# A change to a kernel

A Trainium2 kernel in raw Bass. Each change is traced through the code before it is run; then its result is given, and at the end why.

## The inputs

From the reference program:

~~~python
kernel_name = 'mk_adaln_d1_jaxref_r8_09cd5b'
_drawn_inputs = setup_inputs
def setup_inputs(seed: int=0):
    np.random.seed(seed)
    _w = jnp.asarray
    def _L0_attn_setup():
        import jax, jax.numpy as jnp
        import numpy as np
        D = 128
        key = jax.random.key(seed)
        ks = jax.random.split(key, 7)
        s = 1.0 / np.sqrt(D)
        return {'x': jax.random.normal(ks[0], (4, 256, D), dtype=jnp.float32), 'Wq': jax.random.uniform(ks[1], (D, D), jnp.float32, -s, s), 'bq': jax.random.uniform(ks[2], (D,), jnp.float32, -s, s), 'Wk': jax.random.uniform(ks[3], (D, D), jnp.float32, -s, s), 'bk': jax.random.uniform(ks[4], (D,), jnp.float32, -s, s), 'Wv': jax.random.uniform(ks[5], (D, D), jnp.float32, -s, s), 'bv': jax.random.uniform(ks[6], (D,), jnp.float32, -s, s)}
    _L0_attn_in = _L0_attn_setup()
    def _L0_ffn_setup():
        import jax, jax.numpy as jnp
        import numpy as np
        EMBED_DIM = 128
        HIDDEN_DIM = 512
        NUM_EXPERTS = 8
        TOP_K = 2
        key = jax.random.key(seed)
        ks = jax.random.split(key, 4)
        std1 = float(np.sqrt(2.0 / EMBED_DIM))
        std2 = float(np.sqrt(2.0 / HIDDEN_DIM))
        x = jax.random.normal(ks[0], (1, 256, EMBED_DIM), dtype=jnp.float32)
        w_router = jax.random.normal(ks[1], (EMBED_DIM, NUM_EXPERTS), dtype=jnp.float32) * 0.02
        w1 = jax.random.normal(ks[2], (NUM_EXPERTS, EMBED_DIM, HIDDEN_DIM), dtype=jnp.float32) * std1
        b1 = jnp.zeros((NUM_EXPERTS, HIDDEN_DIM), dtype=jnp.float32)
        w2 = jax.random.normal(ks[3], (NUM_EXPERTS, HIDDEN_DIM, EMBED_DIM), dtype=jnp.float32) * std2
        b2 = jnp.zeros((NUM_EXPERTS, EMBED_DIM), dtype=jnp.float32)
        return {'x': x, 'w_router': w_router, 'w1': w1, 'b1': b1, 'w2': w2, 'b2': b2}
    _L0_ffn_in = _L0_ffn_setup()
    _L0_c = _w((lambda *s: np.random.randn(*s).astype(np.float32) * 0.05)(4, 128))
    _L0_wmod = _w((lambda *s: np.random.randn(*s).astype(np.float32) * 0.05)(128, 6 * 128) * 128 ** (-0.5))
    _d = {'L0_attn_x': _L0_attn_in['x'], 'L0_attn_Wq': _L0_attn_in['Wq'], 'L0_attn_bq': _L0_attn_in['bq'], 'L0_attn_Wk': _L0_attn_in['Wk'], 'L0_attn_bk': _L0_attn_in['bk'], 'L0_attn_Wv': _L0_attn_in['Wv'], 'L0_attn_bv': _L0_attn_in['bv'], 'L0_ffn_w_router': _L0_ffn_in['w_router'], 'L0_ffn_w1': _L0_ffn_in['w1'], 'L0_ffn_b1': _L0_ffn_in['b1'], 'L0_ffn_w2': _L0_ffn_in['w2'], 'L0_ffn_b2': _L0_ffn_in['b2'], 'L0_c': _L0_c, 'L0_wmod': _L0_wmod}
    _x0 = _d['L0_attn_x']
    _d['L0_attn_x'] = jax.random.normal(jax.random.fold_in(jax.random.key(seed), 1), (4, 1024, 128), dtype=_x0.dtype)
    del _x0
    return _d
def setup_inputs(seed=0):
    import zlib
    import numpy as np
    out = dict(_drawn_inputs(seed))
    spreads = {'L0_ffn_b1': (0.0, 0.8), 'L0_ffn_b2': (0.0, 0.8)}
    factors = {'L0_attn_bq': 3.924, 'L0_attn_bk': 8.0, 'L0_attn_bv': 3.66}
    for name, (base, spread) in spreads.items():
        noise = np.random.default_rng([zlib.crc32(name.encode()), seed]).standard_normal(out[name].shape)
        drawn = base * np.exp(spread * noise) if base else spread * noise
        out[name] = jnp.asarray(drawn.astype(out[name].dtype))
    for name, factor in factors.items():
        out[name] = (out[name] * factor).astype(out[name].dtype)
    return out
~~~

## The kernel

This version passes the check below. Parts that the changes do not touch are left out, as marked.

~~~python
from contextlib import ExitStack
import concourse.bass as bass
from concourse import mybir
ALU = mybir.AluOpType
ACT = mybir.ActivationFunctionType
AX = mybir.AxisListType
F32 = mybir.dt.float32
F32R = mybir.dt.float32r
I32 = mybir.dt.int32
U32 = mybir.dt.uint32
P = 128
D = 128
B = 4
SEQ = 1024
TPB = SEQ // P
NT = B * TPB
GQ = 4
NG = NT // GQ
# ... lines 19 to 23 left out
HT = NT // HALVES
TILES = (HT * P * TOPK + E * (P - 1)) // P
ROW = D + 2
PAIRS = NT * P * TOPK
NSLOT = HALVES * TILES * P
# ... lines 29 to 41 stand in the diff
YBUF = 16
YSEM = 4
YRUN = YBUF // YSEM
ALL_TILES = HALVES * TILES
CHUNK = 4
NCHUNK = NT // CHUNK
CHOICE_AFTER = {NG // 2 - 1: 1, NG - 3: 1, NG - 2: 1, NG - 1: 1}
POOL_GROUPS = NG // 2 + 1
ROUTE1 = STEPS - NT - 2
SCATTERS = HT * TOPK
SCATTER0 = {ROUTE0 + 2 + n: m for n, m in enumerate((3, 3, 4, 4, 5, 5, 4, 4))}
SCATTER1 = ROUTE1 + 2
SCATTER1_TILES = TILES - 4 - SCATTER1
def rounds_of(i, where):
    if i > NT:
        return TAIL.get(i, (None, None))["ab".index(where)]
    if (i, where) in MOVED:
        return MOVED[i, where]
    if (i, where) in MODS:
        return ("M", MODS[i, where], 0)
    r = (ROUNDS_A if where == "a" else ROUNDS_B).get(i % TPB)
    if r is None:
        return None
    kind, n = r
    if kind == "P":
        b = i // TPB + (0 if n == 7 else 1)
        return ("P", b, n) if 1 <= b < B else None
    first = i - G_STEP[n]
    return ("G", first // GQ, n) if first >= 0 and first % GQ == 0 else None
def logits_step(g):
    return [i for i in range(STEPS) for w in "ab" if rounds_of(i, w) == ("G", g, 2)][0]
def ln1_of(i):
    if i < 2:
# ... lines 75 to 84 stand in the diff
        order += [r for r in (rounds_of(i, "a"), rounds_of(i, "b")) if r]
    return order + [("R", 1, 0)]
def schedule():
    order = [("attend", i) for i in range(NT + 2)]
    order += [("tile", -2), ("tile", -1), ("attend", NT + 2), ("tile", 0), ("tile", 1), ("attend", NT + 3)]
    for i in range(NT + 4, STEPS):
        order += [("tile", i - NT - 2), ("attend", i)]
    for t in range(ROUTE1, ALL_TILES + 1):
        order.append(("tile", t))
        for stage in {0: (0,), 1: (1, 2), 2: (3,)}.get(t - ROUTE1, ()):
            order.append(("route", stage))
        n, rest = divmod((t - TILES - 15) * 2, 3)
# ... lines 97 to 100 left out
    for a in range(HT, NT, CHUNK):
        order += [("weigh", (a, CHUNK)), ("combine", (a, CHUNK))]
    return order
def build(nc, x, Wq, bq, Wk, bk, Wv, bv, w_router, w1, b1, w2, b2, c, wmod, out):
    NTH = {r: n for n, r in enumerate(all_rounds())}
    ORDER = schedule()
    with ExitStack() as ctx:
        def sb(name, shape, dt=F32):
            return ctx.enter_context(nc.sbuf_tensor(name, shape, dt))
        def sem(name):
            return ctx.enter_context(nc.semaphore(name))
        ps_s = ctx.enter_context(nc.psum_tensor("ps_s", [P, 2, SEQ], F32))
        ps_t = ctx.enter_context(nc.psum_tensor("ps_t", [P, TPB, P], F32))
        ps_o = ctx.enter_context(nc.psum_tensor("ps_o", [P, GQ * P], F32))
        ps_m = ctx.enter_context(nc.psum_tensor("ps_m", [P, GQ * P], F32))
        ident = sb("ident", [P, P])
        before = sb("before", [P, P])
# ... lines 118 to 123 left out
        x_sb = sb("x_sb", [P, NT, D])
        wT_hi = sb("wT_hi", [P, 2, D], F32R)
        wT_lo = sb("wT_lo", [P, 2, D], F32R)
        b_cols = sb("b_cols", [P, 2])
        bv_bc = sb("bv_bc", [P, D])
# ... lines 129 to 141 stand in the diff
        rstd1 = sb("rstd1", [P, TPB])
        rstd2 = sb("rstd2", [P, GQ])
        h_f = sb("h_f", [P, 2, GQ * P])
        h_hi = sb("h_hi", [P, SEQ], F32R)
# ... lines 146 to 150 left out
        v_sb = sb("v_sb", [P, 2, TPB, D])
        nmax = sb("nmax", [P, NT])
        rsum = sb("rsum", [P, NT])
        rinv = sb("rinv", [P, NT])
        probs = sb("probs", [P, 2, SEQ])
        pT = sb("pT", [P, 2, TPB, GQ * P])
        early = pT[:, 1].rearrange("p a b -> p (a b)")
# ... lines 158 to 164 stand in the diff
        r_sub = sb("r_sub", [P, GQ, E])
        r_exp = sb("r_exp", [P, GQ, E])
        r_sum = sb("r_sum", [P, GQ])
        r_inv = sb("r_inv", [P, GQ])
        r_prob = sb("r_prob", [P, GQ, E])
        top_w = sb("top_w", [P, NT, 8])
# ... lines 171 to 197 left out
        yy = pT[:, 1].rearrange("p a b -> p (a b)").rearrange("p (n t kd) -> p n t kd", n=4, t=CHUNK)
        y_sb = sb("y_sb", [P, YBUF, D])
        sgn_b = y_sb[:, 0:B]
        wvT = y_sb[:, B]
# ... lines 202 to 204 left out
        slots_dram = nc.dram_tensor("slots", (NSLOT, ROW), F32, kind="Internal").ap()
        y_dram = nc.dram_tensor("pairs", (PAIRS + NSLOT, D), F32, kind="Internal").ap()
        S = {n: sem(n) for n in (
            "ident_ready w_loaded x_loaded c_loaded qkv_bias_loaded router_loaded c_rep_ready wmod_loaded "
            "w1_loaded w2_loaded bias_loaded "
# ... lines 210 to 216 stand in the diff
            "y_mm y_ready dst_ready y_out_0 y_out_1 y_out_2 y_out_3 y_in_0 y_in_1 y_in_2 y_in_3 "
            "weighed gated combined out_done").split()}
        def s(name):
            return S[name]
# ... lines 221 to 227 left out
        def ps_y(t):
            return ps_t[:, t % 2 * 4]
        def bank_of(r):
            kind, who, n = r
            if kind != "P" or who or n == 0:
                return ps_m[:]
            if n <= 4:
                return ps_s[:, (n - 1) // 2, (n - 1) % 2 * 512:(n - 1) % 2 * 512 + 512]
            return {5: ps_t[:, 4:8].rearrange("p a b -> p (a b)"), 6: ps_o[:],
                    7: ps_t[:, 0:4].rearrange("p a b -> p (a b)")}[n]
# ... lines 238 to 241 left out
        def _(sp):
            for b in range(B):
                sp.dma_start(x_sb[:, b * TPB:(b + 1) * TPB], x_t[:, b * TPB:(b + 1) * TPB]).then_inc(s("x_loaded"), 16)
                if b == 0:
                    for h, w in enumerate((Wq, Wk, Wv)):
                        sp.dma_start(w_raw[:, h], w).then_inc(s("w_loaded"), 16)
                    sp.dma_start(wmod_sb, wmod.rearrange("k (j f) -> k j f", j=6)).then_inc(s("wmod_loaded"), 16)
                    sp.dma_start(b_cols[:, 0:1], bq.rearrange("(d o) -> d o", o=1)).then_inc(s("qkv_bias_loaded"), 16)
                    sp.dma_start(b_cols[:, 1:2], bk.rearrange("(d o) -> d o", o=1)).then_inc(s("qkv_bias_loaded"), 16)
                    sp.dma_start(bv_bc[:], bv.rearrange("(o d) -> o d", o=1).to_broadcast([P, D])).then_inc(s("qkv_bias_loaded"), 16)
# ... lines 252 to 255 left out
            sp.dma_start(slots_dram.rearrange("(p t) r -> p t r", p=P),
                         blank[:].rearrange("p (o r) -> p o r", o=1).to_broadcast([P, ALL_TILES, ROW])).then_inc(s("slots_blank"), 16)
            sp.dma_start(w1_sb[:], w1.rearrange("e k h -> k e h")).then_inc(s("w1_loaded"), 16)
            sp.dma_start(b2_bc[:], b2.rearrange("(o e) d -> o (e d)", o=1).to_broadcast([P, E * D])).then_inc(s("bias_loaded"), 16)
# ... lines 260 to 267 left out
            def load_pairs(half):
# ... lines 269 to 271 left out
                for n in range(4):
                    if half:
                        sp.wait_ge(s("combined"), CHUNK * (n + 1))
                    else:
                        sp.wait_ge(s("pv_part"), NT)
                    a = half * HT + n * CHUNK
                    sp.dma_start(yy[:, n], y_pairs[:, a:a + CHUNK]).then_inc(s(f"y_in_{n}"), 16)
            def store(n):
                sp.wait_ge(s("combined"), CHUNK * (n + 1) if n < NCHUNK // HALVES else HT + n + 1 - NCHUNK // HALVES)
                sp.dma_start(out_t[:, n * CHUNK:(n + 1) * CHUNK], x_sb[:, n * CHUNK:(n + 1) * CHUNK]).then_inc(s("out_done"), 16)
# ... lines 282 to 295 left out
        def _(pool):
            chain = [0]
            def link(ins):
                chain[0] += 1
                ins.then_inc(s("pool_chain"), 1)
                pool.wait_ge(s("pool_chain"), chain[0])
            nc.gpsimd.memset(ident[:], 0.0).then_inc(s("pool_chain"), 1)
# ... lines 303 to 307 left out
            nc.gpsimd.affine_select(out=ident[:], in_=ident[:], compare_op=ALU.not_equal, fill=1.0, base=0,
# ... lines 309 to 317 left out
            nc.gpsimd.iota(h2[:, :, D:D + 1], [[TOPK * P, NT], [1, 1]], base=0, channel_multiplier=TOPK, **f)
# ... lines 319 to 327 left out
            def rstd2_of(g):
                pool.wait_ge(s("var2_ready"), g + 1)
                power(rstd2[:], var2[:]).then_inc(s("rstd2_ready"), 1)
            def modulate(g):
# ... lines 332 to 339 stand in the diff
                nc.gpsimd.tensor_tensor(h_lo[:, n * 512:(n + 1) * 512], h_f[:, n], h_hi[:, n * 512:(n + 1) * 512].bitcast(F32),
                                        ALU.subtract).then_inc(s("h_lo_ready"), 1)
            def scatter(half, a, n):
                for m in range(a, min(a + n, SCATTERS)):
# ... lines 344 to 347 left out
                    t, k = divmod(m, TOPK)
                    nc.gpsimd.indirect_dma_start(
                        out=slots_dram, out_offset=bass.IndirectOffsetOnAxis(ap=slot_i[:, half, k, t:t + 1], axis=0),
                        in_=h2[:, half * HT + t], in_offset=None).then_inc(s(f"scattered_{half}"), 16)
# ... lines 352 to 369 stand in the diff
                nc.gpsimd.indirect_dma_start(
                    out=y_dram, out_offset=bass.IndirectOffsetOnAxis(ap=dst_i[:, u, 0:1], axis=0),
                    in_=y_sb[:, u], in_offset=None).then_inc(s(f"y_out_{u // YRUN}"), 16)
# ... lines 373 to 377 left out
            for what, n in ORDER:
                if what == "attend":
                    attend(n)
                if what == "combine" and n[1] == CHUNK:
                    a = n[0]
                    pool.wait_ge(s("gated"), (a - HT) // CHUNK + 1)
                    yc = yy[:, a // CHUNK % 4]
                    nc.gpsimd.tensor_tensor(x_sb[:, a:a + CHUNK], x_sb[:, a:a + CHUNK], yc[:, :, 0:D], ALU.add).then_inc(s("combined"), 1)
# ... lines 386 to 396 left out
        def _(act):
            act.dma_start(cT[:], c.rearrange("b k -> k b"), allow_slow_non_contiguous=True).then_inc(s("c_loaded"), 16)
            act.wait_ge(s("c_loaded"), 16)
            nc.scalar.activation(c_exp[:], cT[:], ACT.Exp, scale=-1.0).then_inc(s("c_exp_ready"), 1)
            act.wait_ge(s("wT_mm"), 1)
            nc.scalar.activation(wvT, ps_o[:, 2 * D:3 * D], ACT.Copy)
            nc.scalar.activation(wT_hi[:].rearrange("p a b -> p (a b)"), ps_o[:, 0:2 * D], ACT.Copy).then_inc(s("wT_hi_ready"), 1)
            def round_of(r):
                kind, who, n = r
                if kind == "P" and n < 2:
                    act.wait_ge(s("m_freed"), NTH[r] + 1)
                    if who >= 1:
                        act.wait_ge(s("m_filled"), NTH[("P", who - 1, 7)] + 1)
                    nc.scalar.activation(h_hi[:, n * 512:(n + 1) * 512], h_f[:, n], ACT.Copy).then_inc(s("h_hi_ready"), 1)
                if kind == "P" and 2 <= n < 6:
                    act.wait_ge(s("m_filled"), NTH[r] + 1)
                    if who == 0 and n == 2:
                        act.wait_ge(s("qkv_bias_loaded"), 48)
                    t_hi = (q_hi, k_hi)[(n - 2) // 2]
                    col = (n % 2) * 512
                    nc.scalar.activation(t_hi[:, who % 2, col:col + 512], bank_of(r), ACT.Identity,
# ... lines 418 to 433 stand in the diff
                if i < NT:
                    act.wait_ge(s("max_ready"), i + 1)
                    if i >= 2:
# ... lines 437 to 446 stand in the diff
                    j = i - 1
                    act.wait_ge(s("turned"), j + 1)
                    if j // GQ >= 2 and j % GQ == 0:
                        act.wait_ge(s("pv_part"), 4 * (j // GQ - 1))
                    q = j % GQ
                    nc.scalar.activation(pT[:, j // GQ % 2, :, q * P:(q + 1) * P], ps_t[:], ACT.Copy).then_inc(s("copied"), 1)
                for where in "ab":
                    r = rounds_of(i, where)
                    if r and r[0] == "G" and r[2] == 2:
# ... lines 456 to 469 left out
            def weigh(a, n):
# ... lines 471 to 473 left out
                for t in range(a, a + n):
                    for k in range(TOPK):
                        y = yy[:, c % 4, t % CHUNK, k * D:(k + 1) * D]
                        if k == 0 or n == 1:
                            ins = nc.scalar.activation(y, y, ACT.Copy, scale=top_w[:, t, k:k + 1])
# ... lines 479 to 489 left out
        def _(dve):
            chain = [0]
            def link(ins):
                chain[0] += 1
                ins.then_inc(s("dve_chain"), 1)
                dve.wait_ge(s("dve_chain"), chain[0])
            def ln1_stats(b, n):
# ... lines 497 to 499 left out
                for t in range(GQ):
                    ins = nc.vector.bn_stats(stats[:, t], x_sb[:, b * TPB + a + t])
                link(ins)
                for t in range(GQ):
                    ins = nc.vector.bn_aggr(mv1[:, a + t], stats[:, t])
                link(ins)
                nc.vector.tensor_scalar(var1[:, a:a + GQ], mv1[:, a:a + GQ, 1], EPS, None, ALU.add).then_inc(s("var1_ready"), 1)
            def ln1_rows(b, n):
                dve.wait_ge(s("rstd1_ready"), 2 * b + n + 1)
                for t in range(n * GQ, (n + 1) * GQ):
                    ins = nc.vector.tensor_scalar(h2[:, b * TPB + t, 0:D], x_sb[:, b * TPB + t], mv1[:, t, 0:1], rstd1[:, t:t + 1],
                                                  ALU.subtract, ALU.mult)
                ins.then_inc(s("z1_ready"), 1)
            def ln2_rows(g):
                dve.wait_ge(s("rstd2_ready"), g + 1)
# ... lines 515 to 528 stand in the diff
                link(nc.vector.tensor_scalar(g, g, 0.25, None, ALU.max))
                nc.vector.scalar_tensor_tensor(g, sgn, -1.0, g, ALU.add, ALU.mult).then_inc(s("mod_ready"), 1)
            ln1_stats(0, 0)
            dve.wait_ge(s("c_exp_ready"), 1)
            link(nc.vector.tensor_scalar(c_exp[:], c_exp[:], 1.0, None, ALU.add))
            link(nc.vector.reciprocal(c_exp[:], c_exp[:]))
            nc.vector.tensor_tensor(c_silu[:], c_exp[:], cT[:], ALU.mult).then_inc(s("c_silu_ready"), 1)
            ln1_stats(0, 1)
# ... lines 537 to 546 stand in the diff
                    dve.wait_ge(s("m_filled"), NTH[r] + 1)
                    if who >= 1:
                        dve.wait_ge(s("h_lo_ready"), 2 * who + n - 1)
                    nc.vector.tensor_scalar(h_f[:, n], bank_of(r), mod_a[:, 1, who:who + 1], mod_a[:, 0, who:who + 1],
                                            ALU.mult, ALU.add).then_inc(s("m_freed"), 1)
                if kind == "P" and 2 <= n < 6:
                    if who == 0 and n == 2:
                        dve.wait_ge(s("qkv_bias_loaded"), 48)
                    dve.wait_ge(s("qk_hi"), 4 * who + n - 1)
# ... lines 556 to 558 left out
                    nc.vector.scalar_tensor_tensor(t_lo[:, who % 2, col:col + 512], bank_of(r), b_cols[:, w:w + 1],
                                                   t_hi[:, who % 2, col:col + 512].bitcast(F32),
                                                   ALU.add, ALU.subtract).then_inc(s("m_freed"), 1)
                if kind == "P" and n >= 6:
                    dve.wait_ge(s("m_filled"), NTH[r] + 1)
                    a = (n - 6) * GQ
                    nc.vector.tensor_tensor(v_sb[:, who % 2, a:a + GQ], bank_of(r).rearrange("p (a b) -> p a b", a=GQ),
                                            bv_bc[:].rearrange("p (o d) -> p o d", o=1).to_broadcast([P, GQ, D]),
                                            ALU.add).then_inc(s("m_freed"), 1)
                if kind == "R":
                    dve.wait_ge(s("m_filled"), NTH[r] + 1)
                    m = ps_m[:, 0:2 * HT * E].rearrange("p (w t e) -> p w t e", w=2, e=E)
# ... lines 571 to 601 stand in the diff
                nc.vector.tensor_tensor(r_sub[:], lg, r_max[:].rearrange("p (t o) -> p t o", o=1).to_broadcast([P, GQ, E]),
                                        ALU.subtract).then_inc(s("choice_sub"), 1)
            def choose_end(g):
                a, h = g * GQ, g * GQ % HT
                dve.wait_ge(s("choice_exp"), g + 1)
                link(nc.vector.tensor_reduce(r_sum[:], r_exp[:], AX.X, ALU.add))
                link(nc.vector.reciprocal(r_inv[:], r_sum[:]))
                link(nc.vector.tensor_tensor(r_prob[:], r_exp[:], r_inv[:].rearrange("p (t o) -> p t o", o=1).to_broadcast([P, GQ, E]),
                                             ALU.mult))
# ... lines 611 to 618 left out
                nc.vector.tensor_copy(h2[:, a:a + GQ, D + 1], f[:, :, 1])
                for k in range(TOPK):
                    ins = nc.vector.tensor_tensor(hot[:, k, h:h + GQ], iota_e[:].rearrange("p (o e) -> p o e", o=1).to_broadcast([P, GQ, E]),
                                                  f[:, :, k:k + 1].to_broadcast([P, GQ, E]), ALU.is_equal)
                link(ins)
                nc.vector.tensor_tensor(hot2[:, h:h + GQ], hot[:, 0, h:h + GQ], hot[:, 1, h:h + GQ], ALU.add).then_inc(s("choice_made"), 1)
            def route(half, stage):
                if stage == 0:
                    link(nc.vector.tensor_tensor_scan(upto[:].rearrange("p e t -> p (e t)"), keep[:].rearrange("p e t -> p (e t)"),
                                                      totals[:].rearrange("p e t -> p (e t)"), 0.0, ALU.mult, ALU.add))
                    link(nc.vector.tensor_tensor(cmp_n[:], upto[:, :, HT - 1:HT].to_broadcast([P, E, THR]),
                                            thr[:].rearrange("p (o j) -> p o j", o=1).to_broadcast([P, E, THR]), ALU.is_gt))
                    link(nc.vector.tensor_tensor(upto[:], upto[:], totals[:], ALU.subtract))
                    link(nc.vector.tensor_reduce(n_tiles[:], cmp_n[:], AX.X, ALU.add))
                    link(nc.vector.tensor_tensor_scan(end_t[:], ones[:, 0:E], n_tiles[:], 0.0, ALU.mult, ALU.add))
                    link(nc.vector.tensor_tensor(base_e[:], end_t[:], n_tiles[:], ALU.subtract))
                if stage == 1:
                    link(nc.vector.tensor_scalar(base_e[:], base_e[:], float(P), float(half * TILES * P), ALU.mult, ALU.add))
                    link(nc.vector.tensor_tensor(pos[:], pos[:],
                                                 upto[:].rearrange("p e t -> p t e"), ALU.add))
                    link(nc.vector.tensor_tensor(pos[:], pos[:], base_e[:].rearrange("p (o e) -> p o e", o=1).to_broadcast([P, HT, E]), ALU.add))
                if stage == 2:
                    for k in range(TOPK):
                        ins = nc.vector.tensor_tensor(pos_k[:, k], pos[:], hot[:, k], ALU.mult)
                    link(ins)
                    link(nc.vector.tensor_reduce(slot_f[:], pos_k[:], AX.X, ALU.add))
                    nc.vector.tensor_copy(slot_i[:, half], slot_f[:]).then_inc(s("route_slots"), 1)
                if stage == 3:
                    link(nc.vector.tensor_tensor(cmp_t[:], iota_t[:].rearrange("p (t o) -> p t o", o=1).to_broadcast([P, TILES, E]),
                                                 end_t[:].rearrange("p (o e) -> p o e", o=1).to_broadcast([P, TILES, E]), ALU.is_ge))
                    te = tile_e[:, half * TILES:(half + 1) * TILES]
                    link(nc.vector.tensor_reduce(te, cmp_t[:], AX.X, ALU.add))
                    link(nc.vector.tensor_scalar(te, te, float(E - 1), None, ALU.min))
                    nc.vector.tensor_copy(tile_i[:, half * TILES:(half + 1) * TILES], te).then_inc(s("route_tiles"), 1)
                    dve.wait_ge(s("route_tiles"), half + 1)
            def choices(i):
                for g in range(NG):
# ... lines 656 to 661 stand in the diff
                if i == ROUTE0 + 1:
                    choices(i)
                if rounds_of(i, "a"):
# ... lines 665 to 670 stand in the diff
                    route(0, 2)
                if i == NT - 1:
# ... lines 673 to 689 stand in the diff
            def tile(t):
                if t == -2:
                    dve.wait_ge(s("bias_loaded"), 32)
                    dve.wait_ge(s("w1_loaded"), 16)
                if t + 2 < ALL_TILES:
# ... lines 695 to 701 left out
                    nc.vector.tensor_scalar(dst_f[:, n:n + 1], xs[:, w, D + 1:D + 2], tile_e[:, n:n + 1],
                                            xs[:, w, D:D + 1], ALU.is_equal, ALU.add).then_inc(s("dst_ready"), 1)
# ... lines 704 to 708 left out
                if t >= 1:
# ... lines 710 to 715 left out
                    nc.vector.tensor_tensor(y_sb[:, u], ps_y(t - 1), b2_bc[:, bass.ds(expert.pop(t - 1) * D, D)],
                                            ALU.add).then_inc(s("y_ready"), 1)
            combines = [0]
            def combine(a, n):
                combines[0] += 1
                dve.wait_ge(s("weighed"), combines[0])
                yc = yy[:, a // CHUNK % 4, a % CHUNK:a % CHUNK + n]
                if n == 1:
                    link(nc.vector.tensor_tensor(yc[:, :, 0:D], yc[:, :, 0:D], yc[:, :, D:2 * D], ALU.add))
                else:
                    for t in range(n):
# ... lines 727 to 743 stand in the diff
            ins.then_inc(s("c_rep_ready"), 1)
            for n in range(2, 8):
                round_of(("P", 0, n))
            for what, n in ORDER:
# ... lines 748 to 751 left out
                if what == "route":
                    if n == 0:
                        round_of(("R", 1, 0))
# ... lines 755 to 758 left out
        def _(pe):
            def product3(o, l_hi, l_lo, r_hi, r_lo, first=True, last=True):
                nc.tensor.matmul(o, l_hi, r_hi, start=first, stop=False)
                nc.tensor.matmul(o, l_hi, r_lo, start=False, stop=False)
                return nc.tensor.matmul(o, l_lo, r_hi, start=False, stop=last)
            pe.wait_ge(s("w_loaded"), 48)
            pe.wait_ge(s("ident_ready"), 1)
            for w in range(3):
                ins = nc.tensor.transpose(ps_o[:, w * D:(w + 1) * D], w_raw[:, w], ident[:])
# ... lines 768 to 774 stand in the diff
                kind, who, n = r
                if NTH[r] >= 8:
                    pe.wait_ge(s("m_freed"), NTH[r])
                bank = bank_of(r)
                if kind == "P" and n < 2:
                    pe.wait_ge(s("z1_ready"), 2 * who + n + 1)
                    for t in range(GQ):
                        ins = nc.tensor.transpose(bank[:, t * P:(t + 1) * P], h2[:, who * TPB + n * GQ + t, 0:D], ident[:])
                if kind == "P" and 2 <= n < 6:
                    if n < 4:
                        pe.wait_ge(s("h_lo_ready"), 2 * who + n - 1)
                    if n == 2:
                        if who == 0:
                            pe.wait_ge(s("wT_lo_ready"), 1)
                            pe.wait_ge(s("mod_ready"), 1)
                    w, col = (n - 2) // 2, (n % 2) * 512
                    ins = product3(bank, wT_hi[:, w], wT_lo[:, w], h_hi[:, col:col + 512], h_lo[:, col:col + 512])
                if kind == "P" and n >= 6:
                    for t in range(GQ):
                        ins = nc.tensor.matmul(bank[:, t * P:(t + 1) * P], h_f[:, n - 6, t * P:(t + 1) * P], wvT, start=True, stop=True)
                if kind == "R":
                    pe.wait_ge(s("choice_made"), (who + 1) * NG // 2)
                    m = hot2[:].rearrange("p t e -> p (t e)")
                    nc.tensor.matmul(ps_m[:, 0:HT * E], before[:], m, start=True, stop=True)
                    ins = nc.tensor.matmul(ps_m[:, HT * E:2 * HT * E], ones[:], m, start=True, stop=True)
# ... lines 800 to 810 stand in the diff
                        ins = nc.tensor.transpose(ps_m[:, t * P:(t + 1) * P], h2[:, who * GQ + t, 0:D], ident[:])
                if kind == "G" and n == 2:
                    if who == 0:
                        pe.wait_ge(s("router_loaded"), 16)
# ... lines 815 to 837 stand in the diff
                    return
                pe.wait_ge(s("exp_ready"), j + 1)
                if j == 0:
                    pe.wait_ge(s("m_freed"), NTH[("P", 0, 7)] + 1)
                if j >= 1:
                    pe.wait_ge(s("copied"), j)
                for kb in range(TPB):
                    ins = nc.tensor.transpose(ps_t[:, kb], probs[:, j % 2, kb * P:(kb + 1) * P], ident[:])
                ins.then_inc(s("turned"), 1)
            def attend(i):
                if i < NT:
                    b = i // TPB
                    if i >= 2:
                        pe.wait_ge(s("exp_ready"), i - 1)
                    if i % TPB == 0:
                        pe.wait_ge(s("m_freed"), NTH[("P", b, 5)] + 1)
                    q = (i % TPB) * P
                    for half in range(2):
                        ins = product3(ps_s[:, i % 2, half * 512:(half + 1) * 512], q_hi[:, b % 2, q:q + P], q_lo[:, b % 2, q:q + P],
                                       k_hi[:, b % 2, half * 512:(half + 1) * 512], k_lo[:, b % 2, half * 512:(half + 1) * 512])
                    ins.then_inc(s("scores"), 1)
                if rounds_of(i, "a"):
# ... lines 860 to 867 stand in the diff
                if i < NT - 1:
                    turn(i - 1)
                if last and last[0] == "R":
                    round_of(last)
            expert = {}
            def tile(t):
                if t + 2 < ALL_TILES:
# ... lines 875 to 878 left out
                    elif t == -2:
                        pe.wait_ge(s("exp_ready"), NT)
                    nc.tensor.transpose(ps_x(n), xs[:, n % NBUF, 0:D], ident[:]).then_inc(s("xT_mm"), 1)
# ... lines 882 to 884 left out
                if 0 <= t < ALL_TILES:
                    if t == 0:
                        pe.wait_ge(s("w2_loaded"), 16)
                        pe.wait_ge(s("copied"), NT)
# ... lines 889 to 912 left out
            for what, n in ORDER:
# ... lines 914 to 917 left out
                if what == "route" and n == 0:
                    round_of(("R", 1, 0))
_INS = ['L0_attn_x', 'L0_attn_Wq', 'L0_attn_bq', 'L0_attn_Wk', 'L0_attn_bk', 'L0_attn_Wv', 'L0_attn_bv',
        'L0_ffn_w_router', 'L0_ffn_w1', 'L0_ffn_b1', 'L0_ffn_w2', 'L0_ffn_b2', 'L0_c', 'L0_wmod']
def kernel(**inputs):
# ... lines 923 to 928 left out
    for name in _INS:
        a = _np.ascontiguousarray(inputs[name])
        arrays[f"in_{name}_dram"] = a
        args.append(nc.dram_tensor(f"in_{name}_dram", a.shape, _mybir.dt.from_np(a.dtype), kind="ExternalInput").ap())
    args.append(nc.dram_tensor("out_dram", (B, SEQ, D), F32, kind="ExternalOutput").ap())
# ... lines 934 to 936 left out
~~~

## The check

Each version is built for the chip and then run in the instruction-level simulator with its race detector on. The run must end, and the outputs must be finite and agree with the reference within bounds. A version can fail by a data race, a semaphore race, a deadlock, NaN or inf, wrong values, a read of memory that it has not written, or a refusal by the build. The simulator fills memory that was never written with NaN and refuses most reads of bytes that still belong to an earlier tile. The race detector takes semaphore waits and drains, with what follows from them, as order. Queue order serves between TensorE's matmuls and transposes, except in the row-tile case below; on another engine it does not order a compute instruction's write after an earlier compute instruction's read, whatever the distance. It also counts as data races, when nothing orders them, two engines on one PSUM bank and 32-partition quadrant, reads included; two matmuls from different row tiles of one tiling mode into one bank and quadrant; and two Pool instructions in which different Q7 cores both read or both write the same 16 partitions, the cores being counted from each operand's start partition. A wait on an engine's compute instruction covers its earlier compute instructions. Most reads of SBUF or PSUM bytes last written under another tensor's name are refused, padding included.

## Change 1, to the kernel above

~~~diff
--- before.py
+++ after.py
@@ -29,13 +29,13 @@
 EPS = 1e-5
 THR = HT
 ROUNDS_A = {0: ("P", 7), 2: ("G", 2), 3: ("P", 1), 4: ("P", 2), 5: ("P", 4), 6: ("P", 5), 7: ("P", 6)}
-ROUNDS_B = {1: ("G", 1), 2: ("P", 0), 3: ("G", 0), 4: ("P", 3), 5: ("G", 1), 6: ("G", 2), 7: ("G", 0)}
-G_STEP = {0: 7, 1: 9, 2: 10}
+ROUNDS_B = {1: ("G", 1), 2: ("P", 0), 4: ("P", 3), 5: ("G", 1), 6: ("G", 2)}
+G_STEP = {1: 9, 2: 10}
+X1_STEP = 4
 MODS = {(0, "a"): 0, (0, "b"): 1, (1, "a"): 2, (1, "b"): 3}
 ROUTE0 = GQ * (NG // 2 - 1) + G_STEP[2]
-MOVED = {(ROUTE0 + 1, "a"): ("G", NG // 2, 0), (ROUTE0 + 1, "b"): ("R", 0, 0),
-         (ROUTE0 + 2, "a"): ("P", B - 1, 6), (ROUTE0 + 2, "b"): ("P", B - 1, 7)}
-TAIL = {NT + 1: (None, ("G", NG - 1, 0)), NT + 2: (("G", NG - 2, 1), ("G", NG - 2, 2)),
+MOVED = {(ROUTE0 + 1, "b"): ("R", 0, 0)}
+TAIL = {NT + 1: (("G", NG - 2, 1), ("G", NG - 2, 2)),
         NT + 3: (None, ("G", NG - 1, 1)), NT + 4: (None, ("G", NG - 1, 2))}
 STEPS = NT + 6
 NBUF = 6
@@ -75,10 +75,17 @@
         return (1, i)
     b, n = {TPB - 2: (2, 0), 0: (1, 1)}.get(i % TPB, (B, 0))
     return (i // TPB + b, n) if i // TPB + b < B else None
-def parts_of(i):
+def products_of(i):
     if i >= NT - 1:
-        return {NT - 1: [(NG - 1, 0), (NG - 1, 1)], NT: [(NG - 1, 2)], NT + 1: [(NG - 1, 3)]}.get(i, [])
-    return [divmod(i - 3, GQ)] if i >= 3 else []
+        return {NT - 1: [NT - 4, NT - 3], NT: [NT - 2], NT + 1: [NT - 1]}.get(i, [])
+    return [i - 3] if i >= 3 else []
+def sums_of(i):
+    if i >= NT:
+        return {NT: [NT - 4, NT - 3], NT + 1: [NT - 2, NT - 1]}.get(i, [])
+    return [i - X1_STEP] if i >= X1_STEP else []
+def summed(i):
+    last = max(sums_of(i), default=0)
+    return last // GQ if last % GQ == GQ - 1 else None
 def all_rounds():
     order = [("P", 0, n) for n in range(8)]
     for i in range(STEPS):
@@ -129,13 +136,13 @@
         cT = sb("cT", [P, B])
         c_exp = sb("c_exp", [P, B])
         c_silu = sb("c_silu", [P, B])
-        mod_a = sb("mod_a", [P, 3, B])
-        sgn_a = sb("sgn_a", [P, B])
-        mod_b = sb("mod_b", [P, B, 3, D])
+        mod_a = sb("mod_a", [P, 2, B])
+        mod_b = sb("mod_b", [P, B, 4, D])
         wr_sb = sb("wr_sb", [P, E])
         stats = sb("stats", [P, GQ, 6])
         mv1 = sb("mv1", [P, TPB, 2])
-        mv2 = sb("mv2", [P, GQ, 2])
+        stats2 = sb("stats2", [P, GQ, 6])
+        mv2 = sb("mv2", [P, 2, GQ, 2])
         var1 = sb("var1", [P, TPB])
         var2 = sb("var2", [P, GQ])
         mhalf = sb("mhalf", [P, GQ])
@@ -158,7 +165,7 @@
         w_raw = early[:, 0:3 * D].rearrange("p (w d) -> p w d", w=3)
         wmod_sb = early[:, 3 * D:9 * D].rearrange("p (j f) -> p j f", j=6)
         c_rep = early[:, 9 * D:(9 + B) * D].rearrange("p (b f) -> p b f", b=B)
-        oT = sb("oT", [P, GQ * P])
+        o_gated = sb("o_gated", [P, GQ, D])
         h2 = sb("h2", [P, NT, ROW])
         logits = sb("logits", [P, NT, E])
         r_max = sb("r_max", [P, GQ])
@@ -210,7 +217,7 @@
             "mod_mm mod_ready c_exp_ready c_silu_ready wT_mm wT_hi_ready wT_lo_ready "
             "var1_ready rstd1_ready var2_ready rstd2_ready z1_ready z2_ready dve_chain pool_chain "
             "m_filled m_freed h_hi_ready h_lo_ready qk_hi "
-            "scores max_ready exp_ready turned copied pv_part o_scaled h2_ready "
+            "scores max_ready exp_ready turned copied pv_part o_taken sum_made h2_ready "
             "choice_sub choice_exp choice_made route_slots route_tiles blank_ready "
             "slots_blank scattered_0 scattered_1 x_in_0 x_in_1 x_in_2 x_in_3 x_in_4 x_in_5 "
             "xT_mm xT_ready hid_mm tile_weights gelu_ready "
@@ -332,8 +339,8 @@
                 pool.wait_ge(s("z2_ready"), g + 1)
                 rows = h2[:, g * GQ:(g + 1) * GQ, 0:D]
                 b = g * GQ // TPB
-                link(nc.gpsimd.tensor_tensor(rows, rows, mod_b[:, b, 1:2].to_broadcast([P, GQ, D]), ALU.mult))
-                nc.gpsimd.tensor_tensor(rows, rows, mod_b[:, b, 0:1].to_broadcast([P, GQ, D]), ALU.add).then_inc(s("h2_ready"), 1)
+                link(nc.gpsimd.tensor_tensor(rows, rows, mod_b[:, b, 2:3].to_broadcast([P, GQ, D]), ALU.mult))
+                nc.gpsimd.tensor_tensor(rows, rows, mod_b[:, b, 1:2].to_broadcast([P, GQ, D]), ALU.add).then_inc(s("h2_ready"), 1)
             def h_low(b, n):
                 k = 2 * b + n
                 pool.wait_ge(s("h_hi_ready"), k + 1)
@@ -352,18 +359,16 @@
             def attend(i):
                 if i in SCATTER0:
                     scatter(0, sum(n for j, n in SCATTER0.items() if j < i), SCATTER0[i])
-                for where in "ab":
-                    r = rounds_of(i - 1, where) if i else None
-                    if r and r[0] == "G" and r[2] == 0 and r[1] < POOL_GROUPS:
-                        modulate(r[1])
+                if summed(i - 1) is not None and summed(i - 1) < POOL_GROUPS:
+                    modulate(summed(i - 1))
                 if ln1_of(i):
                     rstd1_of(*ln1_of(i))
                 for where in "ab":
                     r = rounds_of(i, where)
                     if r and r[0] == "P" and r[2] < 2:
                         h_low(r[1], r[2])
-                    if r and r[0] == "G" and r[2] == 0:
-                        rstd2_of(r[1])
+                if summed(i) is not None:
+                    rstd2_of(summed(i))
             def send(t):
                 u = t % YBUF
                 pool.wait_ge(s("y_ready"), t + 1)
@@ -418,16 +423,10 @@
                                          bias=b_cols[:, (n - 2) // 2:(n - 2) // 2 + 1]).then_inc(s("qk_hi"), 1)
                 if kind == "M":
                     act.wait_ge(s("m_filled"), NTH[r] + 1)
-                    nc.scalar.activation(mod_b[:, who].rearrange("p j f -> p (j f)"), ps_m[:, 0:3 * D], ACT.Copy).then_inc(s("m_freed"), 1)
+                    nc.scalar.activation(mod_b[:, who].rearrange("p j f -> p (j f)"), ps_m[:], ACT.Copy).then_inc(s("m_freed"), 1)
                 if kind == "G" and n == 1:
                     act.wait_ge(s("m_filled"), NTH[r] + 1)
                     nc.scalar.activation(h2T, ps_m[:], ACT.Copy).then_inc(s("m_freed"), 1)
-            def scale_output(g):
-                act.wait_ge(s("pv_part"), 4 * (g + 1))
-                if g >= 1:
-                    act.wait_ge(s("m_filled"), NTH[("G", g - 1, 0)] + 1)
-                nc.scalar.activation(oT[:], ps_o[:], ACT.Copy,
-                                     scale=mod_a[:, 2, g * GQ // TPB:g * GQ // TPB + 1]).then_inc(s("o_scaled"), 1)
             def attend(i):
                 if rounds_of(i, "a"):
                     round_of(rounds_of(i, "a"))
@@ -437,10 +436,6 @@
                         act.wait_ge(s("turned"), i - 1)
                     nc.scalar.activation(probs[:, i % 2], ps_s[:, i % 2], ACT.Exp, bias=nmax[:, i:i + 1],
                                          accum_out=rsum[:, i:i + 1]).then_inc(s("exp_ready"), 1)
-                if i >= G_STEP[0] - 1 and (i - G_STEP[0] + 1) % GQ == 0 and i < NT:
-                    scale_output((i - G_STEP[0] + 1) // GQ)
-                if i == NT + 1:
-                    scale_output(NG - 1)
                 if rounds_of(i, "b"):
                     round_of(rounds_of(i, "b"))
                 if 1 <= i <= NT:
@@ -515,14 +510,14 @@
                 b = g * GQ // TPB
                 rows = h2[:, g * GQ:(g + 1) * GQ, 0:D]
                 for t in range(GQ):
-                    ins = nc.vector.tensor_scalar(h2[:, g * GQ + t, 0:D], x_sb[:, g * GQ + t], mv2[:, t, 0:1], rstd2[:, t:t + 1],
+                    ins = nc.vector.tensor_scalar(h2[:, g * GQ + t, 0:D], x_sb[:, g * GQ + t], mv2[:, g % 2, t, 0:1], rstd2[:, t:t + 1],
                                                   ALU.subtract, ALU.mult)
                 if g < POOL_GROUPS:
                     ins.then_inc(s("z2_ready"), 1)
                     return
                 link(ins)
-                link(nc.vector.tensor_tensor(rows, rows, mod_b[:, b, 1:2].to_broadcast([P, GQ, D]), ALU.mult))
-                nc.vector.tensor_tensor(rows, rows, mod_b[:, b, 0:1].to_broadcast([P, GQ, D]), ALU.add).then_inc(s("h2_ready"), 1)
+                link(nc.vector.tensor_tensor(rows, rows, mod_b[:, b, 2:3].to_broadcast([P, GQ, D]), ALU.mult))
+                nc.vector.tensor_tensor(rows, rows, mod_b[:, b, 1:2].to_broadcast([P, GQ, D]), ALU.add).then_inc(s("h2_ready"), 1)
             def clamp(g, sgn):
                 link(nc.vector.tensor_scalar(sgn, g, 0.0, 2.0, ALU.is_ge, ALU.mult))
                 link(nc.vector.scalar_tensor_tensor(g, g, -1.0, g, ALU.mult, ALU.max))
@@ -537,10 +532,10 @@
             ln1_rows(0, 0)
             ln1_rows(0, 1)
             dve.wait_ge(s("mod_mm"), 1)
-            m = ps_t[:, 0, 0:3 * B].rearrange("p (j b) -> p j b", b=B)
+            m = ps_t[:, 0, 0:2 * B].rearrange("p (j b) -> p j b", b=B)
             nc.vector.tensor_copy(mod_a[:, 0], m[:, 0])
-            nc.vector.tensor_scalar(mod_a[:, 1], m[:, 1], 1.0, None, ALU.add)
-            link(nc.vector.tensor_copy(mod_a[:, 2], m[:, 2]))
+            nc.vector.tensor_scalar(mod_a[:, 1], m[:, 1], 1.0, None, ALU.add).then_inc(s("mod_ready"), 1)
+            dve.wait_ge(s("mod_ready"), 1)
             def round_of(r):
                 kind, who, n = r
                 if kind == "P" and n < 2:
@@ -571,31 +566,36 @@
                     nc.vector.tensor_copy(pos[:], m[:, 0])
                     nc.vector.tensor_copy(totals[:], m[:, 1].rearrange("p t e -> p e t")).then_inc(s("m_freed"), 1)
                     dve.wait_ge(s("m_freed"), NTH[r] + 1)
-                if kind == "G" and n == 0:
-                    a = who * GQ
-                    dve.wait_ge(s("exp_ready"), a + GQ)
-                    link(nc.vector.reciprocal(rinv[:, a:a + GQ], rsum[:, a:a + GQ]))
-                    dve.wait_ge(s("m_filled"), NTH[r] + 1)
-                    for t in range(a, a + GQ):
-                        ins = nc.vector.scalar_tensor_tensor(x_sb[:, t], ps_m[:, (t - a) * P:(t - a + 1) * P], rinv[:, t:t + 1],
-                                                             x_sb[:, t], ALU.mult, ALU.add)
-                    ins.then_inc(s("m_freed"), 1)
-                    dve.wait_ge(s("m_freed"), NTH[r] + 1)
-                    for t in range(a, a + GQ):
-                        ins = nc.vector.bn_stats(stats[:, t - a], x_sb[:, t])
-                    link(ins)
-                    if who >= 1:
-                        dve.wait_ge(s("h2_ready"), who)
-                    for t in range(a, a + GQ):
-                        ins = nc.vector.bn_aggr(mv2[:, t - a], stats[:, t - a])
-                    link(ins)
-                    nc.vector.tensor_scalar(var2[:], mv2[:, :, 1], EPS, None, ALU.add).then_inc(s("var2_ready"), 1)
                 if kind == "G" and n == 2:
                     dve.wait_ge(s("m_filled"), NTH[r] + 1)
                     a = who * GQ
                     nc.vector.tensor_copy(logits[:, a:a + GQ], ps_m[:, 0:GQ * E].rearrange("p (t e) -> p t e", e=E)).then_inc(s("m_freed"), 1)
                     dve.wait_ge(s("m_freed"), NTH[r] + 1)
                     choose_begin(who)
+            def take_output(tiles):
+                for j in tiles:
+                    if j == 0:
+                        dve.wait_ge(s("exp_ready"), 2)
+                        link(nc.vector.reciprocal(rinv[:, 0:2], rsum[:, 0:2]))
+                    dve.wait_ge(s("pv_part"), tiles[-1] + 1)
+                    t = j % GQ
+                    nc.vector.scalar_tensor_tensor(o_gated[:, t], ps_o[:, t * P:(t + 1) * P], rinv[:, j:j + 1], mod_b[:, j // TPB, 0],
+                                                   ALU.mult, ALU.mult).then_inc(s("o_taken"), 1)
+            def residual(j):
+                g, t = divmod(j, GQ)
+                dve.wait_ge(s("o_taken"), j + 1)
+                nc.vector.tensor_tensor(x_sb[:, j], x_sb[:, j], o_gated[:, t], ALU.add).then_inc(s("sum_made"), 1)
+                if j + 2 < NT:
+                    dve.wait_ge(s("exp_ready"), j + 3)
+                    nc.vector.reciprocal(rinv[:, j + 2:j + 3], rsum[:, j + 2:j + 3])
+                dve.wait_ge(s("sum_made"), j + 1)
+                link(nc.vector.bn_stats(stats2[:, t], x_sb[:, j]))
+                if t == 0 and g >= 2:
+                    dve.wait_ge(s("h2_ready"), g - 1)
+                ins = nc.vector.bn_aggr(mv2[:, g % 2, t], stats2[:, t])
+                if t == GQ - 1:
+                    link(ins)
+                    nc.vector.tensor_scalar(var2[:], mv2[:, g % 2, :, 1], EPS, None, ALU.add).then_inc(s("var2_ready"), 1)
             def choose_begin(g):
                 lg = logits[:, g * GQ:(g + 1) * GQ]
                 link(nc.vector.tensor_reduce(r_max[:], lg, AX.X, ALU.max))
@@ -656,6 +656,7 @@
                     if logits_step(g) + CHOICE_AFTER.get(g, 3) == i:
                         choose_end(g)
             def attend(i):
+                take_output(sums_of(i)[:1] if i == NT + 1 else sums_of(i))
                 if i < NT:
                     dve.wait_ge(s("scores"), i + 1)
                     nc.vector.tensor_reduce(nmax[:, i:i + 1], ps_s[:, i % 2], AX.X, ALU.max, negate=True).then_inc(s("max_ready"), 1)
@@ -665,6 +666,14 @@
                     round_of(rounds_of(i, "a"))
                 if i % TPB in (1, 2) and i // TPB + 1 < B:
                     ln1_rows(i // TPB + 1, i % TPB - 1)
+                if i == X1_STEP - 1:
+                    dve.wait_ge(s("m_freed"), NTH["M", B - 1, 0] + 1)
+                    clamp(mod_b[:, :, 0], sgn_b)
+                    dve.wait_ge(s("mod_ready"), 2)
+                if i == NT + 1:
+                    take_output(sums_of(i)[1:])
+                for j in sums_of(i):
+                    residual(j)
                 if ln1_of(i):
                     ln1_stats(*ln1_of(i))
                 if i == ROUTE0 + 2:
@@ -673,17 +682,14 @@
                     choices(i)
                 if rounds_of(i, "b"):
                     round_of(rounds_of(i, "b"))
-                for where in "ab":
-                    r = rounds_of(i - 1, where) if i else None
-                    if r and r[0] == "G" and r[2] == 0:
-                        ln2_rows(r[1])
+                if summed(i - 1) is not None:
+                    ln2_rows(summed(i - 1))
                 if i not in (ROUTE0 + 1, NT - 1):
                     choices(i)
                 if i == GQ:
-                    dve.wait_ge(s("m_freed"), NTH["M", B - 1, 0] + 1)
-                    nc.vector.tensor_scalar(mod_b[:, :, 1], mod_b[:, :, 1], 1.0, None, ALU.add)
-                    clamp(mod_b[:, :, 2], sgn_b)
-                    dve.wait_ge(s("mod_ready"), 2)
+                    nc.vector.tensor_scalar(mod_b[:, :, 2], mod_b[:, :, 2], 1.0, None, ALU.add)
+                    clamp(mod_b[:, :, 3], sgn_b)
+                    dve.wait_ge(s("mod_ready"), 3)
                 for stage in {1: (0, 1), 3: (3,)}.get(i - ROUTE0, ()):
                     route(0, stage)
             expert = {}
@@ -727,17 +733,16 @@
                         ins = nc.vector.scalar_tensor_tensor(yc[:, t, 0:D], yc[:, t, D:2 * D], top_w[:, a + t, 1:2], yc[:, t, 0:D],
                                                              ALU.mult, ALU.add)
                     link(ins)
-                    nc.vector.tensor_tensor(yc[:, :, 0:D], yc[:, :, 0:D], mod_b[:, a // TPB, 2:3].to_broadcast([P, n, D]),
+                    nc.vector.tensor_tensor(yc[:, :, 0:D], yc[:, :, 0:D], mod_b[:, a // TPB, 3:4].to_broadcast([P, n, D]),
                                             ALU.mult).then_inc(s("gated"), 1)
                     return
-                link(nc.vector.tensor_tensor(yc[:, :, 0:D], yc[:, :, 0:D], mod_b[:, a // TPB, 2:3].to_broadcast([P, n, D]), ALU.mult))
+                link(nc.vector.tensor_tensor(yc[:, :, 0:D], yc[:, :, 0:D], mod_b[:, a // TPB, 3:4].to_broadcast([P, n, D]), ALU.mult))
                 nc.vector.tensor_tensor(x_sb[:, a:a + n], x_sb[:, a:a + n], yc[:, :, 0:D], ALU.add).then_inc(s("combined"), 1)
             round_of(("P", 0, 0))
             round_of(("P", 0, 1))
             dve.wait_ge(s("wT_hi_ready"), 1)
             nc.vector.tensor_tensor(wT_lo[:].rearrange("p a b -> p (a b)"), ps_o[:, 0:2 * D],
                                     wT_hi[:].bitcast(F32).rearrange("p a b -> p (a b)"), ALU.subtract).then_inc(s("wT_lo_ready"), 1)
-            clamp(mod_a[:, 2], sgn_a[:])
             dve.wait_ge(s("blank_ready"), 1)
             for b in range(B):
                 ins = nc.vector.tensor_scalar(c_rep[:, b], ones[:], c_silu[:, b:b + 1], None, ALU.mult)
@@ -768,7 +773,7 @@
             ins.then_inc(s("wT_mm"), 1)
             pe.wait_ge(s("wmod_loaded"), 16)
             pe.wait_ge(s("c_silu_ready"), 1)
-            for j in range(3):
+            for j in range(2):
                 ins = nc.tensor.matmul(ps_t[:, 0, j * B:(j + 1) * B], wmod_sb[:, j], c_silu[:], start=True, stop=True)
             ins.then_inc(s("mod_mm"), 1)
             def round_of(r):
@@ -800,11 +805,7 @@
                 if kind == "M":
                     if who == 0:
                         pe.wait_ge(s("c_rep_ready"), 1)
-                    ins = nc.tensor.matmul(ps_m[:, 0:3 * D], c_rep[:, who], wmod_sb[:, 3:6].rearrange("p a b -> p (a b)"), start=True, stop=True)
-                if kind == "G" and n == 0:
-                    pe.wait_ge(s("o_scaled"), who + 1)
-                    for t in range(GQ):
-                        ins = nc.tensor.transpose(ps_m[:, t * P:(t + 1) * P], oT[:, t * P:(t + 1) * P], ident[:])
+                    ins = nc.tensor.matmul(ps_m[:], c_rep[:, who], wmod_sb[:, 2:6].rearrange("p a b -> p (a b)"), start=True, stop=True)
                 if kind == "G" and n == 1:
                     pe.wait_ge(s("h2_ready"), who + 1)
                     for t in range(GQ):
@@ -815,23 +816,15 @@
                     for t in range(GQ):
                         ins = nc.tensor.matmul(ps_m[:, t * E:(t + 1) * E], h2T[:, t * P:(t + 1) * P], wr_sb[:], start=True, stop=True)
                 ins.then_inc(s("m_filled"), 1)
-            def add_product(g, part):
-                if part == 0:
-                    pe.wait_ge(s("m_freed"), NTH[("P", g * GQ // TPB, 7)] + 1)
-                    if g >= 1:
-                        pe.wait_ge(s("o_scaled"), g)
-                v = v_sb[:, g * GQ // TPB % 2]
-                if g < NG - 1:
-                    if part % 2 == 0:
-                        pe.wait_ge(s("copied"), GQ * g + part + 2)
-                    q = slice(part // 2 * 2 * P, (part // 2 + 1) * 2 * P)
-                    for kb in range(part % 2 * 4, part % 2 * 4 + 4):
-                        ins = nc.tensor.matmul(ps_o[:, q], v[:, kb], pT[:, g % 2, kb, q], start=(kb == 0), stop=(kb == TPB - 1))
-                else:
-                    pe.wait_ge(s("copied"), GQ * g + part + 1)
-                    q = slice(part * P, (part + 1) * P)
-                    for kb in range(TPB):
-                        ins = nc.tensor.matmul(ps_o[:, q], v[:, kb], pT[:, g % 2, kb, q], start=(kb == 0), stop=(kb == TPB - 1))
+            def add_product(j):
+                if j % TPB == 0:
+                    pe.wait_ge(s("m_freed"), NTH[("P", j // TPB, 7)] + 1)
+                if j >= 1:
+                    pe.wait_ge(s("o_taken"), j - 1 if j == NT - 3 else j)
+                pe.wait_ge(s("copied"), j + 1)
+                q = slice(j % GQ * P, (j % GQ + 1) * P)
+                for kb in range(TPB):
+                    ins = nc.tensor.matmul(ps_o[:, q], pT[:, j // GQ % 2, kb, q], v_sb[:, j // TPB % 2, kb], start=(kb == 0), stop=(kb == TPB - 1))
                 ins.then_inc(s("pv_part"), 1)
             def turn(j):
                 if not 0 <= j < NT:
@@ -860,8 +853,8 @@
                     round_of(rounds_of(i, "a"))
                 if i >= NT - 1:
                     turn(i - 1)
-                for g, part in parts_of(i):
-                    add_product(g, part)
+                for j in products_of(i):
+                    add_product(j)
                 last = rounds_of(i, "b")
                 if last and last[0] != "R":
                     round_of(last)
~~~

### Trace

1. The diff in order.
- Constants: G round 0 disappears, `X1_STEP = 4`, MOVED keeps only R,0, and TAIL puts G6,1 and G6,2 at NT+1.
- `products_of`, `sums_of` and `summed` replace `parts_of`.
- Buffers: mod_a becomes [P,2,B], mod_b [P,B,4,D]; sgn_a and oT go; stats2, a two-slot mv2 and o_gated arrive.
- Semaphores: o_scaled goes; o_taken and sum_made arrive.
- Pool: mod_b indices shift, and modulate/rstd2_of follow `summed`.
- ACT: M copies all of ps_m; scale_output goes.
- DVE: take_output and residual are new. The clamp of gate a moves to step 3, and mod_ready counts to 3.
- PE: M has 512 columns, the G0 transposes go, and add_product is per tile with operands swapped.

2. Rounds, with NT=32, NG=8. ROUNDS_B 1 and 5 give G1 for group g at step 4g+9, and ROUNDS_A 2 and ROUNDS_B 6 give G2 at 4g+10. The main part holds g=0..5 (29 and 30 last). TAIL gives G6 at 33 a/b and G7 at 35 and 36. ROUTE0 = 12+10 = 22. Step 23 has P,3,6 in a and R,0 in b; step 24 has P,3,7 in a. Every group has both rounds exactly once. choose_end falls at 13, 17, 21, 23, 29, 31, 34, 37, always before the next choose_begin, and 37 < STEPS=38.

3. Is the product right? `nc.tensor.matmul(ps_o[:, q], pT[..., kb, q], v_sb[..., kb])` contracts keys on partitions and gives [128 queries, D], which is row layout. That matches x_sb and the per-row rinv, so no transpose is needed. q is 128 columns of one bank. `start=(kb == 0)` clears the bits of the whole bank; by the Trainium skill's PSUM page the data stays, and the groups are sequential, so finished tiles survive.

4. Does DVE read ps_o while PE writes it? take_output(j) waits `pv_part >= tiles[-1]+1`; product j waits `o_taken >= j`.
- j=0: at PE step 3, waits m_freed for P,0,7 and copied 1; DVE takes it at step 4.
- j=10: PE step 13 waits o_taken 10, given at the start of DVE step 13; DVE takes it at 14.
- Tail, step 31: products 28 and 29 both need o_taken 28. DVE step 32 takes both only after pv_part 30.
- Product 30 needs o_taken 30. DVE step 33 takes 30 on pv_part 31, product 31 needs o_taken 31, then DVE takes 31 on pv_part 32.
Bank use strictly alternates.

5. Could these waits form a cycle? PE step 31 does turn(30), then 28 (copied 29) and 29 (copied 30); ACT copies tile j at step j+1, so both precede. At step 33 PE first does G6,1, which needs h2_ready 7. That comes from ln2_rows(6) at DVE step 32, because `summed(31)` is 6. Neither depends on PE step 33. DVE step 33 has no work for G6,1, so taking tile 31 is not blocked. G6,2 then waits for ACT's h2T copy, at the start of ACT step 33. No cycle appears. In mid-run, the take at the start of DVE step i waits for PE's product at step i-1, which needs the take at the start of DVE step i-1.

6. rinv: entries 0:2 are written after exp_ready 2 and linked. residual(j) writes rinv[j+2] after exp_ready j+3, and the following linked bn_stats covers it. Tile 30 uses residual(28) and tile 31 uses residual(29), both in step 32, before step 33. Good.

7. o_gated[t]: residual waits o_taken j+1 before reading, and sum_made j+1 covers the read before tile j+4 overwrites it. x_sb is written, then sum_made is waited before bn_stats. stats2[t] is rewritten four tiles later, with dve_chain waits between covering the old bn_aggr.

8. mv2 slot g%2: at t==0, `dve.wait_ge(s("h2_ready"), g - 1)` says group g-2 is modulated, which follows ln2_rows(g-2). The reader indexes g % 2 too. The link at t==3 covers all four bn_aggr before var2. var2 and rstd2 are single: ln2_rows(g-1) waited rstd2_ready g at step 4g+4, before var2 is rewritten at 4g+7 (33 for g=7).

9. h2_ready has two incrementers, Pool for g<5 and DVE after. The old wait for h2_ready `who` before group `who` has weakened. Can DVE's increment for group 5 overtake Pool's for group 4, satisfying PE's wait for 5? ln2_rows(5) waits `rstd2_ready >= 6`. Pool issues rstd2_of(5) in attend(27), after modulate(4) in attend(24), and a wait on an engine's compute instruction covers its earlier compute instructions. The overtaking is excluded.

10. mod_b: `wmod_sb[:, 2:6]` is gate a, shift, scale, gate b, in slots 0..3. 4*128 = 512 fp32 fills one bank and matches mod_b[:, who]. Readers use 2 for scale, 1 for shift, 3 for the last gate. The clamp of slot 0 at DVE step 3 waits m_freed for M3 (12), freed at step 1, then mod_ready 2; the first take is step 4. Slot 2 gets its 1.0 at step 4, the first reader being step 8. sgn_b is reused only after mod_ready 2. It is y_sb[:,0:4], and wvT is y_sb[:,4], so they are disjoint.

11. mod_ready 1 now comes earlier, from the mod_a scale write. PE's wait for 1 still covers DVE's read of ps_t bank 0 before P,0,7 writes it. ps_o before P,0,6 is held by wT_lo_ready. DVE's own wait covers both mod_a writes before P,0,0.

12. pT: ACT's wait `pv_part >= 4*(j//GQ-1)` still means group g-2 is finished, with one count per tile; SP's wait for NT still means all 32. v_sb[b%2] is rewritten at step 8b-1, and the last product of batch b-2 is PE step 8b-6, covered by m_filled.

13. With o_scaled gone, does PE learn of tile 31's take before any tile work writes ps_o? The banks of the expert products are in left-out lines. The printed ones use ps_t for ps_y, and ps_x waits exp_ready, so nothing printed writes ps_o then. Whether left-out lines name h2T through a removed buffer is also not visible.

14. Pool: summed(i) occurs at i%4==3 and ln1_of at 6 and 0 of 8, so rstd waits do not cross. At i%8==3 h_low precedes rstd2_of, and DVE's residual does not wait for it. Space grows about 2.1 KiB; the total cannot be formed.

15. Weighing: no fault is found. The riskiest new access is DVE's read of ps_o between PE's per-tile products, closed by `pe.wait_ge(s("o_taken"), j - 1 if j == NT - 3 else j)` with the pv_part wait. The weakened h2_ready order is closed by the rstd2_ready wait. What remains open is the left-out use of ps_o in tile. The forecast is a pass.

Verdict before the run: it passes the check (chance of passing: 84 in 100).

### Result

The version passed the check.

## Why change 1 passed

A near version failed with a data race:

~~~text
PsumBankConflict: PSUM bank conflict (core 0): DVE READ(ps_o) and the earlier PE WRITE(ps_o) both use PSUM bank 6, partitions 0-31, and nothing orders them: the earlier instruction is PE instruction #118 and engine DVE is only synchronized with PE instructions through #110.
Prior Instruction I-6081 :  PE Matmult out=[dt.float32@ps_o_set+128:[[512, 128], [1, 128]]] in=[dt.float32@v_sb_set+896:[[2048, 128], [1, 128]], dt.float32@pT_set+3712:[[8192, 128], [1, 128]]] start_tensor_calc=False stop_tensor_calc=True tile_size=(128, 128) tile_position=(0, 0)  update:S[pv_part]++1
[cut]
~~~

From that version to this one (the hunks that bear on the fault; one other is left out):

~~~diff
--- before.py
+++ after.py
@@ -574,17 +573,20 @@
                     dve.wait_ge(s("m_freed"), NTH[r] + 1)
                     choose_begin(who)
+            def take_output(tiles):
+                for j in tiles:
+                    if j == 0:
+                        dve.wait_ge(s("exp_ready"), 2)
+                        link(nc.vector.reciprocal(rinv[:, 0:2], rsum[:, 0:2]))
+                    dve.wait_ge(s("pv_part"), tiles[-1] + 1)
+                    t = j % GQ
+                    nc.vector.scalar_tensor_tensor(o_gated[:, t], ps_o[:, t * P:(t + 1) * P], rinv[:, j:j + 1], mod_b[:, j // TPB, 0],
+                                                   ALU.mult, ALU.mult).then_inc(s("o_taken"), 1)
             def residual(j):
                 g, t = divmod(j, GQ)
-                if j == 0:
-                    dve.wait_ge(s("exp_ready"), 1)
-                    link(nc.vector.reciprocal(rinv[:, 0:1], rsum[:, 0:1]))
-                dve.wait_ge(s("pv_part"), j + 1)
-                nc.vector.scalar_tensor_tensor(o_gated[:, t], ps_o[:, t * P:(t + 1) * P], rinv[:, j:j + 1], mod_b[:, j // TPB, 0],
-                                               ALU.mult, ALU.mult).then_inc(s("o_taken"), 1)
                 dve.wait_ge(s("o_taken"), j + 1)
                 nc.vector.tensor_tensor(x_sb[:, j], x_sb[:, j], o_gated[:, t], ALU.add).then_inc(s("sum_made"), 1)
-                if j + 1 < NT:
-                    dve.wait_ge(s("exp_ready"), j + 2)
-                    nc.vector.reciprocal(rinv[:, j + 1:j + 2], rsum[:, j + 1:j + 2])
+                if j + 2 < NT:
+                    dve.wait_ge(s("exp_ready"), j + 3)
+                    nc.vector.reciprocal(rinv[:, j + 2:j + 3], rsum[:, j + 2:j + 3])
                 dve.wait_ge(s("sum_made"), j + 1)
                 link(nc.vector.bn_stats(stats2[:, t], x_sb[:, j]))
@@ -655,4 +657,5 @@
                         choose_end(g)
             def attend(i):
+                take_output(sums_of(i)[:1] if i == NT + 1 else sums_of(i))
                 if i < NT:
                     dve.wait_ge(s("scores"), i + 1)
@@ -664,8 +667,10 @@
                 if i % TPB in (1, 2) and i // TPB + 1 < B:
                     ln1_rows(i // TPB + 1, i % TPB - 1)
-                if i == GQ - 1:
+                if i == X1_STEP - 1:
                     dve.wait_ge(s("m_freed"), NTH["M", B - 1, 0] + 1)
                     clamp(mod_b[:, :, 0], sgn_b)
                     dve.wait_ge(s("mod_ready"), 2)
+                if i == NT + 1:
+                    take_output(sums_of(i)[1:])
                 for j in sums_of(i):
                     residual(j)
@@ -815,6 +820,6 @@
                 if j % TPB == 0:
                     pe.wait_ge(s("m_freed"), NTH[("P", j // TPB, 7)] + 1)
-                if j >= GQ:
-                    pe.wait_ge(s("o_taken"), j - GQ + 1)
+                if j >= 1:
+                    pe.wait_ge(s("o_taken"), j - 1 if j == NT - 3 else j)
                 pe.wait_ge(s("copied"), j + 1)
                 q = slice(j % GQ * P, (j % GQ + 1) * P)
~~~

All four query tiles share bank 6 through `ps_o`. DVE reads one 128-column slice while PE is due to write the next, and disjoint columns do not help: the PSUM page and the detector both count by bank and quadrant.

The order has two halves. PE: `pe.wait_ge(s("o_taken"), j - 1 if j == NT - 3 else j)`. DVE: `dve.wait_ge(s("pv_part"), tiles[-1] + 1)`. Product 10 waits for ten takes, so the read of tile 9 is over. Products 28 and 29 are issued together after 28 takes, and DVE reads neither before `pv_part` 30. Products 30 and 31 wait for 30 and 31 takes.

The near version had `if j >= GQ:` with `j - GQ + 1`, which protects only the same column slice, and a DVE wait for `j + 1`. Product j+1 could therefore run during the read of tile j. Its message names a Matmult into `ps_o_set+128`, slice 1, with `pT_set+3712` (kb 7, slice 1, even group) and `S[pv_part]++1`, against a DVE read of `ps_o`. The read is likely that of the tile before; its tile number is not printed. DVE was synchronized only through #110, not #118. The takes also moved ahead of the `scores` wait, and the last one to its own call, to fit the tighter PE wait.

On a chip. No chip run of this version is shown, and a pass in the simulator leaves that open.

The trace in hindsight. The forecast was right. Step 4 decided it, by recounting both waits through the doubled pair 28 and 29; step 5 closes the deadlock that the tighter wait could bring. Step 14 is false twice. "summed(i) occurs at i%4==3": `sums_of(33)` is [30, 31], so summed(33) is 7 and 33 % 4 is 1. "ln1_of at 6 and 0 of 8": `if i < 2` also gives (1, 1) at step 1. Neither makes a step that has both, so the conclusion stands. Step 13 left the tile code's banks and possible uses of a removed buffer in left-out lines; the pass settles both for the simulator.

To carry over. When a PSUM bank read once per group becomes one read slice by slice between matmuls, check that each matmul waits for every earlier slice's read, except a read that itself waits for that matmul, and that each read waits for every matmul already allowed into the bank, special last trips included.
